# A change to a kernel

A Trainium2 kernel in raw Bass. Each change is traced through the code before it is run; then its result is given, and at the end why.

## The inputs

From the reference program:

~~~python
kernel_name = 'mk_gps_d1_gnn_r8_8fad8c'
~~~

The reference program's inputs, by name, type and shape:

~~~text
x: float32 [6250, 256]
src: int32 [200000]
dst: int32 [200000]
L0_gnn_W0: float32 [256, 256]
L0_gnn_att_src0: float32 [4, 64]
L0_gnn_att_dst0: float32 [4, 64]
L0_gnn_bias0: float32 [256]
L0_gnn_ln_g0: float32 [256]
L0_gnn_ln_b0: float32 [256]
L0_gnn_W1: float32 [256, 256]
L0_gnn_att_src1: float32 [4, 64]
L0_gnn_att_dst1: float32 [4, 64]
L0_gnn_bias1: float32 [256]
L0_gnn_ln_g1: float32 [256]
L0_gnn_ln_b1: float32 [256]
L0_gnn_W2: float32 [256, 256]
L0_gnn_att_src2: float32 [1, 256]
L0_gnn_att_dst2: float32 [1, 256]
L0_gnn_bias2: float32 [256]
L0_gnn_ln_g2: float32 [256]
L0_gnn_ln_b2: float32 [256]
L0_mix_Wqkv: float32 [768, 256]
L0_mix_ln1_g: float32 [256]
L0_mix_ln1_b: float32 [256]
L0_mix_W1: float32 [256, 256]
L0_mix_b1: float32 [256]
L0_mix_W2: float32 [256, 256]
L0_mix_b2: float32 [256]
L0_mix_ln2_g: float32 [256]
L0_mix_ln2_b: float32 [256]
L0_ffn_gamma: float32 [256]
L0_ffn_beta: float32 [256]
L0_ffn_Wr: float32 [256, 8]
L0_ffn_br: float32 [8]
L0_ffn_W1: float32 [8, 256, 512]
L0_ffn_b1: float32 [8, 512]
L0_ffn_W2: float32 [8, 512, 256]
L0_ffn_b2: float32 [8, 256]
~~~

## The kernel

This version passes the check below. Parts that the changes do not touch are left out, as marked.

~~~python
from contextlib import ExitStack
from itertools import zip_longest
import concourse.bass as bass
from concourse import mybir
F32 = mybir.dt.float32
BF16 = mybir.dt.bfloat16
I32 = mybir.dt.int32
ALU = mybir.AluOpType
ACT = mybir.ActivationFunctionType
AX = mybir.AxisListType
P = 128
N = 6250
C = 256
E = 200000
NB = -(-N // P)
TAIL = N - (NB - 1) * P
NPAD = NB * P
H = 4
D = C // H
RW = C + H
GE = 2 * P
TG = -(-E // GE)
WG = 8
# ... lines 24 to 27 left out
TC = -(-(TG + 1) // P)
# ... lines 29 to 31 left out
RING = 4
ROWS_SEEN = "a node block is at most NB - 1, as the walk clamps it"
class Chain:
    def __init__(self, eng, sem, base=0):
        self.eng, self.sem, self.base, self.n = eng, sem, base, 0
    def add(self, ins):
        ins.then_inc(self.sem, 1)
        self.n += 1
    def wait(self):
        self.eng.wait_ge(self.sem, self.base + self.n)
    def link(self, ins):
        self.add(ins)
        self.wait()
# ... lines 45 to 47 left out
class Phase:
# ... lines 49 to 58 left out
    def sb(self, name, shape, dt=F32):
        return self.ctx.enter_context(self.nc.sbuf_tensor(f"{self.name}_{name}", shape, dt))
    def ps(self, name, shape, dt=F32):
        return self.ctx.enter_context(self.nc.psum_tensor(f"{self.name}_{name}", shape, dt))
    def sem(self, name):
        self.sems.append(self.nc.alloc_semaphore(f"{self.name}_{name}"))
        return self.sems[-1]
    def block(self):
        return self.ctx.enter_context(self.nc.Block())
# ... lines 68 to 93 left out
        last = ph.sb("last", [P, GC, 2, P])
# ... lines 95 to 115 left out
        block = ph.block()
        rowT = -(-NG // 2)
        assert rowT <= 512
        flat = dr["dst_pad"].rearrange("t e -> (t e)")
# ... lines 120 to 208 left out
            ch.link(v.tensor_copy(st["words"][:, :], wordS[:, :]))
# ... lines 210 to 253 left out
def broadcast_row(vec):
    return vec.rearrange("(a n) -> a n", a=1).broadcast_to([P, vec.shape[0]])
# ... lines 256 to 262 left out
TILE_RING = 4
def over_ring(eng, step):
    assert NB % TILE_RING == 1
    for slot in range(TILE_RING):
        step(0, slot, False)
    with eng.Fori(1, NB // TILE_RING) as i:
        for slot in range(TILE_RING):
# ... lines 270 to 277 left out
def is_zero(i):
    return isinstance(i, int) and i == 0
def node_phase(nc, layer, st, io, dr):
    first, final = layer == 0, layer == 3
    acc, ADM, own = st["acc"], st["ADM"], st["own"]
    with Phase(nc, f"node{layer}") as ph:
        X = ph.sb("X", [P, TILE_RING, C])
        rows = ph.sb("rows", [P, TILE_RING, RW])
        prev = ph.sb("prev", [P, TILE_RING, C])
        mix = ph.sb("mix", [P, TILE_RING, C])
        O = ph.sb("O", [P, TILE_RING, C])
        Hn = ph.sb("Hn", [P, TILE_RING, C])
        hT = ph.sb("hT", [P, TILE_RING, 2, P])
# ... lines 291 to 298 left out
        WT = ph.sb("WT", [P, 2, C])
# ... lines 300 to 305 left out
        psA = [ph.ps(f"psA{k}", [P, 512]) for k in range(2)]
# ... lines 307 to 313 left out
        w_turned = ph.sem("w_turned")
        wT_ready = ph.sem("wT_ready")
# ... lines 316 to 332 left out
        block = ph.block()
# ... lines 334 to 501 left out
            def step(i, slot, last):
                following = iter(()) if last else gather_in(i + (slot + 1) // TILE_RING, (slot + 1) % TILE_RING, False)
                for _ in zip_longest(following, finish(i, slot, last)):
                    pass
# ... lines 506 to 568 left out
def edge_phase(nc, layer, st, dr):
    acc, ADM, ident, iota = st["acc"], st["ADM"], st["ident"], st["iota"]
    srcT, relT, lastT, words, rises = (st[n] for n in ("srcT", "relT", "lastT", "words", "rises"))
# ... lines 572 to 574 left out
    with Phase(nc, f"edges{layer}") as ph:
# ... lines 576 to 590 left out
        before = ph.sb("before", [P, H, WG])
        after = ph.sb("after", [P, H, WG])
# ... lines 593 to 610 left out
        gathered = [ph.sem(f"gathered{r}") for r in range(RING)]
# ... lines 612 to 632 left out
        summed = ph.sem("summed")
# ... lines 634 to 638 left out
        block = ph.block()
# ... lines 640 to 653 left out
        def exists(i, r, ahead):
            return not isinstance(i, int) or r + ahead < RING
# ... lines 656 to 664 left out
        def _(sp):
            def step(i, r, last):
                w = 4 * i + r
                sp.wait_ge(ran, w + 1)
                sp.dma_start(reset[:, r, :], dr["reset"].rearrange("g h j e -> (g h j) e")[bass.ds(w * S3, S3), :]
                             ).then_inc(reset_in[r], 16)
            over_windows(sp, step)
        @block.gpsimd
        def _(g):
            def step(i, r, last):
                w = 4 * i + r
                g.wait_ge(index_ready, w + 1)
                wait_apart(g, summed, WG * (w + 1), passed_pool)
                for s in range(WS):
                    g.indirect_dma_start(G[r][:, s, :], None, dr["rows"],
                                         bass.IndirectOffsetOnAxis(index[r][:, s:s + 1], 0)).then_inc(gathered[r], 16)
# ... lines 681 to 750 left out
        def _(pe):
# ... lines 752 to 783 left out
            def sums(w, r, groups):
                for g in groups:
# ... lines 786 to 793 left out
                    mm.then_inc(summed, 1)
# ... lines 795 to 803 left out
            def step(i, r, last):
                w = 4 * i + r
# ... lines 806 to 821 stand in the diff
        @block.vector
        def _(v):
            v.sem_inc(ran, RING)
            v.sem_inc(diff_ready, 2)
            v.sem_inc(added, BANKS)
            v.tensor_copy(identb[:, :], ident[:, :]).then_inc(consts, 1)
# ... lines 828 to 830 left out
            def onehots(w, r, c, again=True):
                if again and c == 0:
                    v.wait_ge(ohf_ready, 2 * (w - 2) + 2)
                rel = relT[:, bass.ds(w * WG + 2 * c, 2), :].rearrange("p g j -> p (g j)")
                v.tensor_tensor(OHb[r % 2][:, 4 * c:4 * c + 4, :], iota[:, :].unsqueeze(1).broadcast_to([P, 4, P]),
                                rel.unsqueeze(2).broadcast_to([P, 4, P]), ALU.is_equal).then_inc(oh_ready, 1)
            STEPS = 21
            def step_of(ch, ins):
                ch.add(ins)
                yield
                ch.wait()
            def split(ch, x, to, left, sem):
# ... lines 843 to 845 left out
                v.tensor_tensor(to[2], left, to[1], ALU.subtract).then_inc(sem, 1)
# ... lines 847 to 867 left out
            def maxima(w, r, ch):
# ... lines 869 to 874 left out
                flat = [t[:, :, :].rearrange("p h g -> p (h g)") for t in (here, before, after)]
# ... lines 876 to 908 left out
            def weigh(w, r, c):
                v.wait_ge(weights_ready, w + 1)
                g4 = G[r][:, 4 * c:4 * c + 4, :].rearrange("p s (h f) -> p (s h) f", h=H)
                v.tensor_tensor(g4[:, :, 0:D], g4[:, :, 0:D], g4[:, :, D:D + 1].broadcast_to([P, 4 * H, D]), ALU.mult
                                ).then_inc(weighed, 1)
            def fade_sums(w, b):
# ... lines 915 to 917 left out
                v.tensor_tensor(a, a, fade[:, :].unsqueeze(2).broadcast_to([P, H, D + 1]), ALU.mult).then_inc(faded, 1)
            def add(w, g, b):
                v.wait_ge(summed, WG * w + g + 1 + WG * RING)
# ... lines 921 to 926 left out
            for w in range(2):
                for c in range(4):
                    onehots(w, w, c, False)
            ch = scan(0, 0, 0)
            assert len(list(first_stage(0, 0, ch))) == 21
            def step(i, r, last):
                w = 4 * i + r
                n = (r + 1) % RING
                more = exists(i, r, 2)
# ... lines 936 to 984 stand in the diff
    with Phase(nc, name) as ph:
        stats = ph.sb("stats", [P, NB, 6])
# ... lines 987 to 999 left out
        block = ph.block()
        @block.sync
        def _(sp):
            if gain is not None:
                for n, vec in enumerate((gain, offset)):
                    sp.dma_start(vecs[:, n, :], broadcast_row(vec)).then_inc(vecs_in, 16)
        @block.gpsimd
        def _(g):
            g.memset(eps[:, :], LN_EPS).then_inc(eps_set, 1)
        @block.scalar
        def _(a):
            a.wait_ge(eps_set, 1)
            a.wait_ge(moments, NB)
            a.activation(sd[:, :], mv[:, :, 1], ACT.Sqrt, bias=eps[:, :]).then_inc(sd_ready, 1)
# ... lines 1014 to 1037 left out
def move_tiles(nc, name, to, of):
# ... lines 1039 to 1041 left out
        block = ph.block()
# ... lines 1043 to 1045 left out
        def _(v):
            if len(of.shape) == 2 and of.shape[0] == N:
                v.memset(to[:, NB - 1, :], 0.0).then_inc(cleared, 1)
# ... lines 1049 to 1061 left out
GH = P // M_D
def turn_weights(nc, name, w_dram, out, ident):
    rows = w_dram.shape[0]
    with Phase(nc, name) as ph:
        w = ph.sb("w", [P, rows // P, C])
        ps = [ph.ps(f"ps{k}", [P, 512]) for k in range(2)]
# ... lines 1068 to 1070 left out
        block = ph.block()
        @block.sync
        def _(sp):
            sp.dma_start(w[:, :, :], w_dram.rearrange("(r p) c -> p r c", p=P)).then_inc(w_in, 16)
        @block.tensor
        def _(pe):
            pe.wait_ge(w_in, 16)
            for r in range(rows // P):
                if r >= 2:
                    pe.wait_ge(copied, r - 1)
                for k in range(2):
                    mm = pe.transpose(ps[r % 2][:, k * P:(k + 1) * P], w[:, r, k * P:(k + 1) * P], ident[:, :])
                mm.then_inc(turned, 1)
        @block.vector
        def _(v):
            for r in range(rows // P):
                v.wait_ge(turned, r + 1)
                v.tensor_copy(out[:, :, r * P:(r + 1) * P], ps[r % 2][:, 0:C].rearrange("p (k o) -> p k o", k=2)
                              ).then_inc(copied, 1)
            v.wait_ge(copied, rows // P)
def tile_of(t, b):
    return t[:, bass.ds(b, 1), :].rearrange("p a c -> p (a c)")
def stage_tiles(g, buf, stage, staged, turned):
    def step(i, half, last):
        b = 2 * i + half
        g.wait_ge(turned, b + 1)
        g.tensor_copy(stage[:, half, :], tile_of(buf, b)).then_inc(staged, 1)
    over_tiles(g, step)
def turn_tile(pe, stage, half, ps, ident):
# ... lines 1100 to 1106 stand in the diff
        stage = ph.sb("stage", [P, 2, C])
        xs = ph.sb("xs", [P, 2, C])
        low = ph.sb("low", [P, 2, C])
# ... lines 1110 to 1112 left out
        psA = [ph.ps(f"psA{k}", [P, 512]) for k in range(2)]
        psK = [ph.ps(f"psK{k}", [P, 512]) for k in range(2)]
        psV = [ph.ps(f"psV{k}", [P, 512]) for k in range(2)]
        staged = ph.sem("staged")
        turned = ph.sem("turned")
        xT_ready = ph.sem("xT_ready")
# ... lines 1119 to 1121 left out
        v_ready = ph.sem("v_ready")
        kp_ready = ph.sem("kp_ready")
        outer = ph.sem("outer")
# ... lines 1125 to 1133 stand in the diff
        @block.tensor
        def _(pe):
            for s in (turned, kv_ready, outer):
                pe.sem_inc(s, 2)
            pe.wait_ge(ones_set, 1)
            def keys_values(b, half):
                pe.wait_ge(staged, b + 1)
                pe.wait_ge(xT_ready, b + 1)
                turn_tile(pe, stage, half, psA[half], ident).then_inc(turned, 1)
                pe.wait_ge(xT_ready, b + 3)
# ... lines 1144 to 1208 left out
def mix_queries(nc, st, XN, WT, KV):
    ident = st["ident"]
    with Phase(nc, "queries") as ph:
        stage = ph.sb("stage", [P, 2, C])
        xs = ph.sb("xs", [P, 2, C])
# ... lines 1214 to 1218 left out
        psA = [ph.ps(f"psA{k}", [P, 512]) for k in range(2)]
        psQ = [ph.ps(f"psQ{k}", [P, 512]) for k in range(2)]
        psT = [ph.ps(f"psT{k}", [P, 512]) for k in range(2)]
        staged = ph.sem("staged")
        turned = ph.sem("turned")
        xT_ready = ph.sem("xT_ready")
# ... lines 1225 to 1231 left out
        block = ph.block()
        KW = P + GH
        @block.gpsimd
        def _(g):
            stage_tiles(g, XN, stage, staged, turned)
# ... lines 1237 to 1259 left out
            def step(i, half, last):
                b = 2 * i + half
                if not last:
                    queries(b + 1, 1 - half)
                reads(b, half)
# ... lines 1265 to 1307 left out
            def step(i, half, last):
                b = 2 * i + half
                if not last:
                    feature(b + 1, 1 - half)
                result(b, half)
            over_tiles(v, step)
            v.wait_ge(mixed, NB + 2)
def mix_mlp(nc, st, io, XN, W1T, W2T):
    ident = st["ident"]
    with Phase(nc, "mlp") as ph:
        stage = ph.sb("stage", [P, 2, C])
        xs = ph.sb("xs", [P, 2, C])
        hs = ph.sb("hs", [P, 2, C])
        b1 = ph.sb("b1", [P, 2])
        b2 = ph.sb("b2", [P, C])
        t = ph.sb("t", [P, 2, C])
        psA = [ph.ps(f"psA{k}", [P, 512]) for k in range(2)]
        psH = [ph.ps(f"psH{k}", [P, 512]) for k in range(2)]
        psY = [ph.ps(f"psY{k}", [P, 512]) for k in range(2)]
        biases_in = ph.sem("biases_in")
        staged = ph.sem("staged")
        turned = ph.sem("turned")
        xT_ready = ph.sem("xT_ready")
        hidden = ph.sem("hidden")
        gelu_ready = ph.sem("gelu_ready")
        y_ready = ph.sem("y_ready")
        biased = ph.sem("biased")
        added = ph.sem("added")
        block = ph.block()
        @block.sync
        def _(sp):
            with nc.allow_non_contiguous_dma(reason="256 words, once"):
                sp.dma_start(b1[:, :], io["mix_b1"].rearrange("(k p) -> p k", p=P)).then_inc(biases_in, 16)
            sp.dma_start(b2[:, :], broadcast_row(io["mix_b2"])).then_inc(biases_in, 16)
        @block.gpsimd
        def _(g):
            stage_tiles(g, XN, stage, staged, turned)
        @block.tensor
        def _(pe):
            for s in (turned, hidden, y_ready):
                pe.sem_inc(s, 2)
            def up(b, half):
# ... lines 1350 to 1359 left out
            def down(b, half):
                pe.wait_ge(gelu_ready, b + 3)
                pe.wait_ge(biased, b + 1)
                for k in range(2):
                    mm = pe.matmul(psY[half][:, 0:C], hs[:, half, k * P:(k + 1) * P], W2T[:, k, :],
                                   start=(k == 0), stop=(k == 1))
                mm.then_inc(y_ready, 1)
            up(0, 0)
            def step(i, half, last):
                b = 2 * i + half
                if not last:
                    up(b + 1, 1 - half)
                down(b, half)
            over_tiles(pe, step)
        @block.scalar
        def _(a):
# ... lines 1376 to 1378 left out
            def turn(b, half):
# ... lines 1380 to 1383 left out
            def step(i, half, last):
# ... lines 1385 to 1387 left out
                a.wait_ge(hidden, b + 3)
                a.wait_ge(y_ready, b + 1)
                for g in range(2):
                    ins = a.activation(hs[:, half, g * P:(g + 1) * P], psH[half][:, g * P:(g + 1) * P], ACT.Gelu,
                                       bias=b1[:, g:g + 1])
                ins.then_inc(gelu_ready, 1)
            over_tiles(a, step)
        @block.vector
        def _(v):
            v.sem_inc(biased, 2)
            v.sem_inc(added, 1)
            v.wait_ge(biases_in, 32)
            def step(i, half, last):
                b = 2 * i + half
                v.wait_ge(y_ready, b + 3)
                v.wait_ge(added, b + 1)
                v.tensor_tensor(t[:, half, :], psY[half][:, 0:C], b2[:, :], ALU.add).then_inc(biased, 1)
                v.wait_ge(biased, b + 3)
                v.wait_ge(staged, b + 1)
                v.tensor_tensor(tile_of(XN, b), tile_of(XN, b), t[:, half, :], ALU.add).then_inc(added, 1)
            over_tiles(v, step)
            v.wait_ge(added, NB + 1)
# ... lines 1410 to 1417 stand in the diff
        xs = ph.sb("xs", [P, 2, C])
        Wr = ph.sb("Wr", [P, 2, EX])
        br = ph.sb("br", [P, EX])
        lg = ph.sb("lg", [P, NB, EX])
        top = ph.sb("top", [P, NB, 8])
# ... lines 1423 to 1438 stand in the diff
        found = ph.sem("found")
        chain = ph.sem("chain")
        gap_ready = ph.sem("gap_ready")
        exp_ready = ph.sem("exp_ready")
        block = ph.block()
        @block.sync
# ... lines 1445 to 1453 stand in the diff
                pe.sem_inc(s, 2)
            pe.wait_ge(router_in, 32)
# ... lines 1456 to 1462 stand in the diff
                for k in range(2):
                    mm = pe.matmul(psL[half][:, 0:EX], xs[:, half, k * P:(k + 1) * P], Wr[:, k, :],
# ... lines 1465 to 1481 stand in the diff
        @block.vector
        def _(v):
            v.sem_inc(biased, 2)
            v.wait_ge(router_in, 32)
            def step(i, half, last):
                b = 2 * i + half
                v.wait_ge(logits, b + 3)
                v.tensor_tensor(tile_of(lg, b), psL[half][:, 0:EX], br[:, :], ALU.add).then_inc(biased, 1)
# ... lines 1490 to 1496 left out
            v.tensor_tensor(gap[:, :], top[:, :, 1], top[:, :, 0], ALU.subtract).then_inc(gap_ready, 1)
            v.wait_ge(found, NB)
            ch = Chain(v, chain)
            ch.link(v.tensor_copy(topf[:, :, :], topi[:, :, 0:2]))
            v.wait_ge(exp_ready, 1)
            ch.link(v.tensor_scalar(den[:, :], w[:, :, 1], 1.0, None, ALU.add))
            ch.link(v.reciprocal(den[:, :], den[:, :]))
            ch.add(v.tensor_copy(w[:, :, 0], den[:, :]))
            ch.link(v.tensor_tensor(w[:, :, 1], w[:, :, 1], den[:, :], ALU.mult))
            places = iota[:, 0:EX].unsqueeze(1).broadcast_to([P, NB, EX])
# ... lines 1507 to 1670 stand in the diff
        st = {"ident": sb("ident", [P, P]), "iota": sb("iota", [P, P])}
        with ExitStack() as inner:
            def sbi(name, shape, dt=F32):
                return inner.enter_context(nc.sbuf_tensor(name, shape, dt))
            for n in ("srcT", "relT", "lastT"):
                st[n] = sbi(n, [P, NG, 2])
            st["words"] = sbi("words", [P, NW], I32)
            st["rises"] = sbi("rises", [P, NW, 2, H * WG], BF16)
            prepare_walk(nc, io["src"], io["dst"], st, dr)
            with ExitStack() as mx:
                XN = mx.enter_context(nc.sbuf_tensor("XN", [P, NB, C], F32))
                WT = mx.enter_context(nc.sbuf_tensor("WT", [P, 2, 3 * C], F32))
                W1T = mx.enter_context(nc.sbuf_tensor("W1T", [P, 2, C], F32))
                W2T = mx.enter_context(nc.sbuf_tensor("W2T", [P, 2, C], F32))
                KV = mx.enter_context(nc.sbuf_tensor("KV", [P, 2, P + GH], F32))
                turn_weights(nc, "turn_qkv", io["mix_Wqkv"], WT, st["ident"])
                turn_weights(nc, "turn_w1", io["mix_W1"], W1T, st["ident"])
# ... lines 1688 to 1694 stand in the diff
                normalize_tiles(nc, "norm_mix2", XN, io["mix_ln2_g"], io["mix_ln2_b"])
                move_tiles(nc, "store_mix", dr["mix"], XN)
            st["acc"] = sbi("acc", [P, NB, RW])
            st["ADM"] = sbi("ADM", [P, NB, 2 * H])
            st["own"] = sbi("own", [P, NB, H])
            node_phase(nc, 0, st, io, dr)
# ... lines 1701 to 1714 stand in the diff
_INS = ["x", "src", "dst"] + _GNN + _MIX + _FFN
def kernel(**inputs):
    import numpy as _np
# ... lines 1718 to 1720 left out
    arrays, io = {}, {}
    for name in _INS:
# ... lines 1723 to 1725 left out
        io[short] = nc.dram_tensor(f"in_{name}", a.shape, mybir.dt.from_np(a.dtype), kind="ExternalInput").ap()
# ... lines 1727 to 1730 left out
~~~

## The check

Each version is built for the chip and then run in the instruction-level simulator with its race detector on. The run must end, and the outputs must be finite and agree with the reference within bounds. A version can fail by a data race, a semaphore race, a deadlock, NaN or inf, wrong values, a read of memory that it has not written, or a refusal by the build. The simulator fills memory that was never written with NaN and refuses most reads of bytes that still belong to an earlier tile.

## Change 1, to the kernel above

~~~diff
--- before.py
+++ after.py
@@ -806,16 +806,17 @@
                 n = (r + 1) % RING
                 if not last:
                     turn_run(w + 1)
-                sums(w, r, range(0, 3))
+                sums(w, r, range(0, 1))
                 if not last:
                     segments(w + 1, n)
-                sums(w, r, range(3, 6))
+                sums(w, r, range(1, 4))
                 if exists(i, r, 2):
                     turn_scores(w + 2, r)
+                if exists(i, r, 2):
                     turn_onehots(w + 2, r, 0)
                 if not last:
                     spread(w + 1, n)
-                sums(w, r, range(6, WG))
+                sums(w, r, range(4, 8))
                 if exists(i, r, 2):
                     turn_onehots(w + 2, r, 1)
             over_windows(pe, step)
@@ -936,49 +937,39 @@
                 stage = iter(())
                 if not last:
                     stage = first_stage(w + 1, n, scan(w + 1, i + (r + 1) // RING, n))
+                def first(steps):
+                    for _ in range(steps):
+                        next(stage, None)
                 this = blocks_of(v, w)
                 weigh(w, r, 0)
-                next(stage, None)
+                first(5)
+                weigh(w, r, 1)
                 b = next(this)
                 fade_sums(w, b)
-                next(stage, None)
-                weigh(w, r, 1)
-                next(stage, None)
+                first(2)
                 add(w, 0, b)
-                next(stage, None)
+                first(2)
+                if more:
+                    onehots(w + 2, r, 0)
+                first(2)
                 add(w, 1, next(this))
-                next(stage, None)
+                first(2)
+                if more:
+                    onehots(w + 2, r, 1)
+                first(2)
+                if more:
+                    onehots(w + 2, r, 2)
+                first(2)
                 weigh(w, r, 2)
                 add(w, 2, next(this))
-                next(stage, None)
+                first(4)
+                weigh(w, r, 3)
                 add(w, 3, next(this))
-                next(stage, None)
-                if more:
-                    onehots(w + 2, r, 0)
-                next(stage, None)
-                weigh(w, r, 3)
-                next(stage, None)
-                if more:
-                    onehots(w + 2, r, 1)
-                next(stage, None)
                 add(w, 4, next(this))
-                next(stage, None)
-                next(stage, None)
-                if more:
-                    onehots(w + 2, r, 2)
-                next(stage, None)
-                add(w, 5, next(this))
-                next(stage, None)
-                next(stage, None)
-                next(stage, None)
-                next(stage, None)
                 if more:
                     onehots(w + 2, r, 3)
-                next(stage, None)
-                add(w, 6, next(this))
-                for _ in stage:
-                    pass
-                add(w, 7, next(this))
+                for g in range(5, WG):
+                    add(w, g, next(this))
             over_windows(v, step)
             v.wait_ge(added, WG * NW + BANKS)
 def normalize_tiles(nc, name, buf, gain, offset):
@@ -1100,7 +1091,7 @@
     for k in range(2):
         mm = pe.transpose(ps[:, k * P:(k + 1) * P], stage[:, half, k * P:(k + 1) * P], ident[:, :])
     return mm
-def mix_keys(nc, st, XN, WT, KV):
+def mix_keys(nc, st, XN, WT, KV, xslot):
     ident = st["ident"]
     VW = P + 2
     with Phase(nc, "keys") as ph:
@@ -1125,9 +1116,21 @@
         ones_set = ph.sem("ones_set")
         cleared = ph.sem("cleared")
         kv_out = ph.sem("kv_out")
+        zeros = ph.sb("zeros", [P, 8 * C])
+        zeros_set = ph.sem("zeros_set")
+        slots_cleared = ph.sem("slots_cleared")
         block = ph.block()
+        @block.sync
+        def _(sp):
+            sp.wait_ge(zeros_set, 1)
+            for t in range(0, NT, 8):
+                k = min(8, NT - t)
+                sp.dma_start(xslot[t * P:(t + k) * P, :].rearrange("(p k) c -> p (k c)", p=P), zeros[:, 0:k * C]
+                             ).then_inc(slots_cleared, 16)
+            sp.wait_ge(slots_cleared, 16 * (-(-NT // 8)))
         @block.gpsimd
         def _(g):
+            g.memset(zeros[:, :], 0.0).then_inc(zeros_set, 1)
             g.memset(v1[:, :, :, P:VW], 1.0).then_inc(ones_set, 1)
             g.memset(KV[:, :, :], 0.0).then_inc(cleared, 1)
             stage_tiles(g, XN, stage, staged, turned)
@@ -1410,8 +1413,8 @@
 EX = 8
 FH = 512
 HC = FH // P
-GT = 4
-def route(nc, st, io, XN, xT, wts):
+NT = (2 * N + EX * (P - 1)) // P
+def route(nc, st, io, XN, W1, W2, b1, b2, wts, slots, owner, dr):
     ident, iota = st["ident"], st["iota"]
     with Phase(nc, "route") as ph:
         stage = ph.sb("stage", [P, 2, C])
@@ -1423,16 +1426,38 @@
         topi = ph.sb("topi", [P, NB, 8], mybir.dt.uint32)
         topf = ph.sb("topf", [P, NB, 2])
         gap = ph.sb("gap", [P, NB])
-        w = ph.sb("w", [P, NB, 2])
+        w = wts
+        upper = ph.sb("upper", [P, P])
+        upperb = ph.sb("upperb", [P, P], BF16)
+        onesb = ph.sb("onesb", [P, P], BF16)
+        valid = ph.sb("valid", [P, 1])
+        chosen = ph.sb("chosen", [P, EX, NB], BF16)
+        go_on = ph.sb("go_on", [P, EX, NB])
+        total = ph.sb("total", [P, EX, NB])
+        upto = ph.sb("upto", [P, EX, NB])
+        place = ph.sb("place", [P, EX, NB])
+        tilesF = ph.sb("tilesF", [P, EX])
+        tilesI = ph.sb("tilesI", [P, EX], I32)
+        ends = ph.sb("ends", [P, EX])
+        starts = ph.sb("starts", [P, EX])
+        slotF = ph.sb("slotF", [P, 2, NB])
+        ownerF = ph.sb("ownerF", [P, NT])
         den = ph.sb("den", [P, NB])
         pick = ph.sb("pick", [P, 2, NB, EX])
         psA = [ph.ps(f"psA{k}", [P, 512]) for k in range(2)]
         psL = [ph.ps(f"psL{k}", [P, 512]) for k in range(2)]
+        psR = ph.ps("psR", [P, 512])
+        psC = ph.ps("psC", [P, 512])
         router_in = ph.sem("router_in")
         staged = ph.sem("staged")
         turned = ph.sem("turned")
         xT_ready = ph.sem("xT_ready")
-        kept = ph.sem("kept")
+        shapes = ph.sem("shapes")
+        chosen_ready = ph.sem("chosen_ready")
+        ranked = ph.sem("ranked")
+        slots_ready = ph.sem("slots_ready")
+        scattered = ph.sem("scattered")
+        experts_in = ph.sem("experts_in")
         logits = ph.sem("logits")
         biased = ph.sem("biased")
         topped = ph.sem("topped")
@@ -1445,9 +1470,29 @@
         def _(sp):
             sp.dma_start(Wr[:, :, :], io["ffn_Wr"].rearrange("(k p) e -> p k e", p=P)).then_inc(router_in, 16)
             sp.dma_start(br[:, :], broadcast_row(io["ffn_br"])).then_inc(router_in, 16)
+            for e in range(EX):
+                sp.dma_start(W1[:, e, :, :], io["ffn_W1"][e].rearrange("(k p) f -> p k f", p=P)).then_inc(experts_in, 16)
+                sp.dma_start(W2[:, e, :, :], io["ffn_W2"][e].rearrange("(c p) o -> p c o", p=P)).then_inc(experts_in, 16)
+                sp.dma_start(b1[:, e, :], broadcast_row(io["ffn_b1"][e])).then_inc(experts_in, 16)
+                sp.dma_start(b2[:, e, :], broadcast_row(io["ffn_b2"][e])).then_inc(experts_in, 16)
+            sp.wait_ge(experts_in, 16 * 4 * EX)
         @block.gpsimd
         def _(g):
+            g.memset(upper[:, :], 1.0).then_inc(shapes, 1)
+            g.memset(valid[:, :], 1.0).then_inc(shapes, 1)
+            g.wait_ge(shapes, 2)
+            g.affine_select(out=upper[:, :], in_=upper[:, :], compare_op=ALU.is_ge, fill=0.0,
+                            base=-1, pattern=[[1, P]], channel_multiplier=-1).then_inc(shapes, 1)
+            g.affine_select(out=valid[:, :], in_=valid[:, :], compare_op=ALU.is_ge, fill=0.0,
+                            base=TAIL - 1, pattern=[[0, 1]], channel_multiplier=-1).then_inc(shapes, 1)
             stage_tiles(g, XN, stage, staged, turned)
+            g.wait_ge(slots_ready, 2)
+            for b in range(NB):
+                n = TAIL if b == NB - 1 else P
+                for k in range(2):
+                    g.indirect_dma_start(dr["xslot"], bass.IndirectOffsetOnAxis(slots[0:n, k, b:b + 1], 0),
+                                         XN[0:n, b, :], None).then_inc(scattered, 16)
+            g.wait_ge(scattered, 16 * 2 * NB)
         @block.tensor
         def _(pe):
             for s in (turned, logits):
@@ -1456,7 +1501,7 @@
             def step(i, half, last):
                 b = 2 * i + half
                 pe.wait_ge(staged, b + 1)
-                pe.wait_ge(kept, b - 1 + 2)
+                pe.wait_ge(xT_ready, b + 1)
                 turn_tile(pe, stage, half, psA[half], ident).then_inc(turned, 1)
                 pe.wait_ge(xT_ready, b + 3)
                 pe.wait_ge(biased, b + 1)
@@ -1465,17 +1510,18 @@
                                    start=(k == 0), stop=(k == 1))
                 mm.then_inc(logits, 1)
             over_tiles(pe, step)
+            pe.wait_ge(chosen_ready, 1)
+            flat = chosen[:, :, :].rearrange("p e b -> p (e b)")
+            pe.matmul(psR[:, 0:EX * NB], upperb[:, :], flat, start=True, stop=True)
+            pe.matmul(psC[:, 0:EX * NB], onesb[:, :], flat, start=True, stop=True).then_inc(ranked, 1)
         @block.scalar
         def _(a):
             a.sem_inc(xT_ready, 2)
-            a.sem_inc(kept, 2)
             def step(i, half, last):
                 b = 2 * i + half
                 a.wait_ge(turned, b + 3)
                 a.wait_ge(logits, b + 1)
                 a.activation(xs[:, half, :], psA[half][:, 0:C], ACT.Copy).then_inc(xT_ready, 1)
-                a.activation(xT[:, :, bass.ds(b * P, P)], psA[half][:, 0:C].rearrange("p (k t) -> p k t", k=2), ACT.Copy
-                             ).then_inc(kept, 1)
             over_tiles(a, step)
             a.wait_ge(gap_ready, 1)
             a.activation(w[:, :, 1], gap[:, :], ACT.Exp).then_inc(exp_ready, 1)
@@ -1507,164 +1553,232 @@
             for k in range(2):
                 ch.add(v.tensor_tensor(pick[:, k, :, :], places, topf[:, :, k:k + 1].broadcast_to([P, NB, EX]), ALU.is_equal))
             ch.wait()
+            v.wait_ge(shapes, 4)
             for k in range(2):
-                ch.add(v.tensor_tensor(pick[:, k, :, :], pick[:, k, :, :], w[:, :, k:k + 1].broadcast_to([P, NB, EX]), ALU.mult))
-            ch.wait()
-            ch.link(v.tensor_tensor(wts[:, :, :], pick[:, 0, :, :], pick[:, 1, :, :], ALU.add))
-def experts(nc, st, io, xT, wts, dr, out):
+                ch.add(v.tensor_scalar(pick[:, k, NB - 1, :], pick[:, k, NB - 1, :], valid[:, :], None, ALU.mult))
+            ch.add(v.tensor_copy(upperb[:, :], upper[:, :]))
+            ch.add(v.memset(onesb[:, :], 1.0))
+            ch.link(v.memset(go_on[:, :, 1:NB], 1.0))
+            ch.link(v.memset(go_on[:, :, 0:1], 0.0))
+            v.tensor_tensor(chosen[:, :, :].rearrange("p e b -> p b e"), pick[:, 0, :, :], pick[:, 1, :, :], ALU.add
+                            ).then_inc(chosen_ready, 1)
+            v.wait_ge(ranked, 1)
+            flat = [t[:, :, :].rearrange("p e b -> p (e b)") for t in (go_on, total, upto, place)]
+            ch.link(v.tensor_copy(flat[1], psC[:, 0:EX * NB]))
+            ch.link(v.tensor_tensor_scan(flat[2], flat[0], flat[1], 0.0, ALU.mult, ALU.add))
+            ch.link(v.tensor_scalar(tilesF[:, :], upto[:, :, NB - 1], float(P - 1), None, ALU.add))
+            ch.link(v.tensor_copy(tilesI[:, :], tilesF[:, :]))
+            ch.link(v.tensor_scalar(tilesI[:, :], tilesI[:, :], 7, None, ALU.arith_shift_right))
+            ch.link(v.tensor_copy(tilesF[:, :], tilesI[:, :]))
+            ch.link(v.tensor_tensor_scan(ends[:, :], go_on[:, 0, 1:EX + 1], tilesF[:, :], 0.0, ALU.mult, ALU.add))
+            ch.link(v.tensor_tensor(starts[:, :], ends[:, :], tilesF[:, :], ALU.subtract))
+            ch.link(v.tensor_scalar(starts[:, :], starts[:, :], float(P), None, ALU.mult))
+            ch.link(v.tensor_tensor(flat[3], flat[2], flat[1], ALU.subtract))
+            ch.link(v.tensor_tensor(flat[3], flat[3], psR[:, 0:EX * NB], ALU.add))
+            ch.link(v.tensor_tensor(place[:, :, :], place[:, :, :], starts[:, :].unsqueeze(2).broadcast_to([P, EX, NB]), ALU.add))
+            for k in range(2):
+                ch.link(v.tensor_tensor(pick[:, k, :, :], pick[:, k, :, :], place[:, :, :].rearrange("p e b -> p b e"), ALU.mult))
+                ch.link(v.tensor_reduce(slotF[:, k, :], pick[:, k, :, :], AX.X, ALU.add))
+                v.tensor_copy(slots[:, k, :], slotF[:, k, :]).then_inc(slots_ready, 1)
+            ch.link(v.tensor_scalar(ownerF[:, :], iota[:, 0:NT], ends[:, 0:1], None, ALU.is_ge))
+            for e in range(1, EX - 1):
+                ch.link(v.scalar_tensor_tensor(out=ownerF[:, :], in0=iota[:, 0:NT], scalar=ends[:, e:e + 1], in1=ownerF[:, :],
+                                               op0=ALU.is_ge, op1=ALU.add))
+            ch.link(v.tensor_copy(owner[:, :], ownerF[:, :]))
+def experts(nc, st, W1, W2, b1, b2, owner, dr):
     ident = st["ident"]
     with Phase(nc, "experts") as ph:
-        W1 = ph.sb("W1", [P, EX, 2, FH])
-        W2 = ph.sb("W2", [P, EX, HC, C])
-        b1 = ph.sb("b1", [P, EX, HC])
-        b2 = ph.sb("b2", [EX, C])
-        wst = ph.sb("wst", [P, GT, EX])
-        wT = ph.sb("wT", [EX, GT * P])
-        hT = ph.sb("hT", [P, 2, HC, GT * P])
-        Y = ph.sb("Y", [P, 2, GT, C])
-        X2 = ph.sb("X2", [P, 2, GT, C])
-        psH = [ph.ps(f"psH{k}", [P, 512]) for k in range(HC)]
-        psY = [ph.ps(f"psY{k}", [P, 512]) for k in range(GT)]
-        w1_in = ph.sem("w1_in")
-        w2_in = ph.sem("w2_in")
-        x2_in = [ph.sem(f"x2_in{k}") for k in range(2)]
-        staged = ph.sem("staged")
-        w_turned = ph.sem("w_turned")
-        wT_ready = ph.sem("wT_ready")
-        hidden = ph.sem("hidden")
-        gelu_ready = ph.sem("gelu_ready")
-        y_ready = ph.sem("y_ready")
-        y_read = ph.sem("y_read")
-        stored = ph.sem("stored")
-        y_out = [ph.sem(f"y_out{k}") for k in range(2)]
+        X = ph.sb("X", [P, TILE_RING, C])
+        xs = ph.sb("xs", [P, 2, C])
+        hid = ph.sb("hid", [P, 2, FH])
+        gel = ph.sb("gel", [P, 2, FH])
+        hT = ph.sb("hT", [P, 2, FH])
+        Y = ph.sb("Y", [P, TILE_RING, C])
+        psX = ph.ps("psX", [P, 2, C])
+        psH = [ph.ps(f"psH{k}", [P, 512]) for k in range(2)]
+        psT = [ph.ps(f"psT{k}", [P, 512]) for k in range(2)]
+        psY = [ph.ps(f"psY{k}", [P, 512]) for k in range(2)]
+        x_in = [ph.sem(f"x_in{k}") for k in range(TILE_RING)]
+        y_out = [ph.sem(f"y_out{k}") for k in range(TILE_RING)]
+        x_turned2 = ph.sem("x_turned2")
+        xs_ready2 = ph.sem("xs_ready2")
+        up2 = ph.sem("up2")
+        hid_ready2 = ph.sem("hid_ready2")
+        gel_ready2 = ph.sem("gel_ready2")
+        h_turned2 = ph.sem("h_turned2")
+        hT_ready2 = ph.sem("hT_ready2")
+        down2 = ph.sem("down2")
+        y_ready2 = ph.sem("y_ready2")
         block = ph.block()
-        FULL = NB // GT
-        assert NB % GT == 1 and FULL % 2 == 0
-        R = EX + 1
-        def over_groups(eng, step):
-            with eng.Fori(0, FULL // 2) as i:
-                step(i, 0, GT)
-                step(i, 1, GT)
-            step(FULL // 2, 0, 1)
+        assert NT % TILE_RING == 1
+        def over_slots(eng, step):
+            for slot in range(TILE_RING):
+                step(0, slot, False)
+            with eng.Fori(1, NT // TILE_RING) as i:
+                for slot in range(TILE_RING):
+                    step(i, slot, False)
+            step(NT // TILE_RING, 0, True)
+        def owner_of(eng, j):
+            return eng.value_load(owner[0:1, bass.ds(j, 1)], min_val=0, max_val=EX - 1)
         @block.sync
         def _(sp):
-            for e in range(EX):
-                sp.dma_start(W1[:, e, :, :], io["ffn_W1"][e].rearrange("(k p) f -> p k f", p=P)).then_inc(w1_in, 16)
-            with nc.allow_non_contiguous_dma(reason="4096 words, once"):
-                sp.dma_start(b1[:, :, :], io["ffn_b1"].rearrange("e (c p) -> p e c", p=P)).then_inc(w1_in, 16)
-            sp.dma_start(b2[:, :], io["ffn_b2"]).then_inc(w2_in, 16)
-            for e in range(EX):
-                sp.dma_start(W2[:, e, :, :], io["ffn_W2"][e].rearrange("(c p) o -> p c o", p=P)).then_inc(w2_in, 16)
-            def step(i, half, nt):
-                q = 2 * i + half
-                sp.wait_ge(stored, q + 1)
-                sp.dma_start(X2[:, half, 0:nt, :], dr["x2"][bass.ds(q * GT * P, nt * P), :].rearrange("(t p) c -> p t c", p=P)
-                             ).then_inc(x2_in[half], 16)
-            over_groups(sp, step)
+            def step(i, slot, last):
+                j = TILE_RING * i + slot
+                if not is_zero(i):
+                    sp.wait_ge(x_turned2, j - 1)
+                sp.dma_start(X[:, slot, :], dr["xslot"][bass.ds(j * P, P), :]).then_inc(x_in[slot], 16)
+            over_slots(sp, step)
         @block.gpsimd
         def _(g):
-            g.sem_inc(stored, 2)
-            def step(i, half, nt):
-                q = 2 * i + half
-                g.wait_ge(w_turned, q + 1)
-                g.tensor_copy(wst[:, 0:nt, :], wts[:, bass.ds(q * GT, nt), :]).then_inc(staged, 1)
-                g.wait_ge(y_read, (q + 1) * R * GT + 1 if nt == GT else q * R * GT + R + 1)
-                if nt == GT:
-                    g.dma_start(out[bass.ds(q * GT * P, GT * P), :].rearrange("(t p) c -> p t c", p=P), Y[:, half, :, :]
-                                ).then_inc(y_out[half], 16)
-                else:
-                    g.dma_start(out[(NB - 1) * P:N, :], Y[0:TAIL, half, 0, :]).then_inc(y_out[half], 16)
-                g.wait_ge(y_out[half], 16 * (i + 1))
-                g.sem_inc(stored, 1)
-            over_groups(g, step)
+            def step(i, slot, last):
+                j = TILE_RING * i + slot
+                g.wait_ge(y_ready2, j + 3)
+                g.dma_start(dr["yslot"][bass.ds(j * P, P), :], Y[:, slot, :]).then_inc(y_out[slot], 16)
+            over_slots(g, step)
+            for slot in range(TILE_RING):
+                g.wait_ge(y_out[slot], 16 * (NT // TILE_RING + (slot == 0)))
         @block.tensor
         def _(pe):
-            pe.sem_inc(w_turned, 1)
-            pe.sem_inc(y_ready, 1)
-            pe.wait_ge(w1_in, 16 * (EX + 1))
-            pe.wait_ge(w2_in, 16 * (EX + 1))
-            def step(i, half, nt):
-                q = 2 * i + half
-                h0 = q * EX * HC
-                y0 = q * R * GT + 1
-                def up(e):
-                    for c in range(HC):
-                        pe.wait_ge(gelu_ready, h0 + e * HC + c + 1)
-                        if e == 0:
-                            pe.wait_ge(wT_ready, q + 1)
-                        for k in range(2):
-                            mm = pe.matmul(psH[c][:, 0:nt * P], W1[:, e, k, c * P:(c + 1) * P],
-                                           xT[:, k, bass.ds(q * GT * P, nt * P)], start=(k == 0), stop=(k == 1))
-                        mm.then_inc(hidden, 1)
-                def down(e):
-                    pe.wait_ge(gelu_ready, h0 + (e + 2) * HC)
-                    for t in range(nt):
-                        pe.wait_ge(y_read, y0 + (e + 1) * nt + t + 1 - nt)
-                        for c in range(HC):
-                            mm = pe.matmul(psY[t][:, 0:C], hT[:, e % 2, c, t * P:(t + 1) * P], W2[:, e, c, :],
-                                           start=(c == 0), stop=(c == HC - 1))
-                        mm.then_inc(y_ready, 1)
-                pe.wait_ge(staged, q + 1)
-                pe.wait_ge(gelu_ready, h0 + HC)
-                for t in range(nt):
-                    mm = pe.transpose(psH[0][0:EX, t * P:(t + 1) * P], wst[:, t, :], ident[:, :])
-                mm.then_inc(w_turned, 1)
-                pe.wait_ge(wT_ready, q + 1)
-                pe.wait_ge(y_read, y0)
-                for t in range(nt):
-                    pe.matmul(psY[t][:, 0:C], wT[:, t * P:(t + 1) * P], b2[:, :], start=True, stop=True).then_inc(y_ready, 1)
-                up(0)
-                for e in range(1, EX):
-                    up(e)
-                    down(e - 1)
-                down(EX - 1)
-            over_groups(pe, step)
+            for s in (x_turned2, up2, h_turned2, down2):
+                pe.sem_inc(s, 2)
+            def turn_x(i, slot):
+                j = TILE_RING * i + slot
+                pe.wait_ge(x_in[slot], 16 * (i + 1))
+                pe.wait_ge(xs_ready2, j + 1)
+                for k in range(2):
+                    mm = pe.transpose(psX[:, slot % 2, k * P:(k + 1) * P], X[:, slot, k * P:(k + 1) * P], ident[:, :])
+                mm.then_inc(x_turned2, 1)
+            def up(j, slot, e):
+                pe.wait_ge(xs_ready2, j + 3)
+                pe.wait_ge(hid_ready2, j + 1)
+                for k in range(2):
+                    mm = pe.matmul(psH[slot % 2][:, :], xs[:, slot % 2, k * P:(k + 1) * P],
+                                   W1[:, bass.ds(e, 1), k, :].rearrange("p a f -> p (a f)"), start=(k == 0), stop=(k == 1))
+                mm.then_inc(up2, 1)
+            def turn_h(j, slot):
+                pe.wait_ge(gel_ready2, j + 3)
+                pe.wait_ge(hT_ready2, j + 1)
+                for c in range(HC):
+                    mm = pe.transpose(psT[slot % 2][:, c * P:(c + 1) * P], gel[:, slot % 2, c * P:(c + 1) * P], ident[:, :])
+                mm.then_inc(h_turned2, 1)
+            def down(j, slot, e):
+                pe.wait_ge(hT_ready2, j + 3)
+                pe.wait_ge(y_ready2, j + 1)
+                for c in range(HC):
+                    mm = pe.matmul(psY[slot % 2][:, 0:C], hT[:, slot % 2, c * P:(c + 1) * P],
+                                   W2[:, bass.ds(e, 1), c, :].rearrange("p a o -> p (a o)"), start=(c == 0), stop=(c == HC - 1))
+                mm.then_inc(down2, 1)
+            turn_x(0, 0)
+            turn_x(0, 1)
+            up(0, 0, owner_of(pe, 0))
+            def step(i, slot, turn):
+                j = TILE_RING * i + slot
+                up(j + 1, slot + 1, owner_of(pe, j + 1))
+                turn_h(j, slot)
+                if turn:
+                    turn_x(i + (slot + 2) // TILE_RING, (slot + 2) % TILE_RING)
+                down(j, slot, owner_of(pe, j))
+            for slot in range(TILE_RING):
+                step(0, slot, True)
+            with pe.Fori(1, NT // TILE_RING - 1) as i:
+                for slot in range(TILE_RING):
+                    step(i, slot, True)
+            for slot in range(TILE_RING):
+                step(NT // TILE_RING - 1, slot, slot < TILE_RING - 1)
+            turn_h(NT - 1, 0)
+            down(NT - 1, 0, owner_of(pe, NT - 1))
         @block.scalar
         def _(a):
-            a.sem_inc(gelu_ready, HC)
-            a.wait_ge(w1_in, 16 * (EX + 1))
-            def step(i, half, nt):
-                q = 2 * i + half
-                h0 = q * EX * HC
-                y0 = q * R * GT + 1
-                a.wait_ge(w_turned, q + 2)
-                a.wait_ge(y_ready, y0)
-                a.activation(wT[:, 0:nt * P], psH[0][0:EX, 0:nt * P], ACT.Copy).then_inc(wT_ready, 1)
-                for e in range(EX):
-                    if e >= 2:
-                        a.wait_ge(y_ready, y0 + e * nt)
-                    for c in range(HC):
-                        a.wait_ge(hidden, h0 + e * HC + c + 1)
-                        a.activation(hT[:, e % 2, c, 0:nt * P], psH[c][:, 0:nt * P], ACT.Gelu, bias=b1[:, e, c:c + 1]
-                                     ).then_inc(gelu_ready, 1)
-            over_groups(a, step)
+            a.sem_inc(xs_ready2, 2)
+            a.sem_inc(gel_ready2, 2)
+            def copy_x(i, slot):
+                j = TILE_RING * i + slot
+                a.wait_ge(x_turned2, j + 3)
+                a.wait_ge(up2, j + 1)
+                a.activation(xs[:, slot % 2, :], psX[:, slot % 2, :], ACT.Copy).then_inc(xs_ready2, 1)
+            def gelu(i, slot):
+                j = TILE_RING * i + slot
+                a.wait_ge(hid_ready2, j + 3)
+                a.wait_ge(h_turned2, j + 1)
+                a.activation(gel[:, slot % 2, :], hid[:, slot % 2, :], ACT.Gelu).then_inc(gel_ready2, 1)
+            copy_x(0, 0)
+            def step(i, slot, last):
+                if not last:
+                    copy_x(i + (slot + 1) // TILE_RING, (slot + 1) % TILE_RING)
+                gelu(i, slot)
+            over_slots(a, step)
         @block.vector
         def _(v):
-            v.sem_inc(y_read, 1)
-            def step(i, half, nt):
-                q = 2 * i + half
-                y0 = q * R * GT + 1
-                v.wait_ge(x2_in[half], 16 * (i + 1))
-                v.wait_ge(stored, q + 1)
-                for e in range(-1, EX):
-                    for t in range(nt):
-                        v.wait_ge(y_ready, y0 + (e + 1) * nt + t + 1)
-                        y = Y[:, half, t, :]
-                        if e < 0:
-                            ins = v.tensor_tensor(y, psY[t][:, 0:C], X2[:, half, t, :], ALU.add)
-                        else:
-                            v.wait_ge(y_read, y0 + e * nt + t + 1)
-                            ins = v.scalar_tensor_tensor(out=y, in0=psY[t][:, 0:C],
-                                                         scalar=wts[:, bass.ds(q * GT + t, 1), e:e + 1].rearrange("p a b -> p (a b)"),
-                                                         in1=y, op0=ALU.mult, op1=ALU.add)
-                        ins.then_inc(y_read, 1)
-            over_groups(v, step)
+            for s in (hid_ready2, hT_ready2, y_ready2):
+                v.sem_inc(s, 2)
+            def bias(j, slot, e):
+                v.wait_ge(up2, j + 3)
+                v.wait_ge(gel_ready2, j + 1)
+                v.tensor_tensor(hid[:, slot % 2, :], psH[slot % 2][:, :],
+                                b1[:, bass.ds(e, 1), :].rearrange("p a f -> p (a f)"), ALU.add).then_inc(hid_ready2, 1)
+            def copy_h(j, slot):
+                v.wait_ge(h_turned2, j + 3)
+                v.wait_ge(down2, j + 1)
+                v.tensor_copy(hT[:, slot % 2, :], psT[slot % 2][:, :]).then_inc(hT_ready2, 1)
+            def result(i, j, slot, e):
+                v.wait_ge(down2, j + 3)
+                if not is_zero(i):
+                    v.wait_ge(y_out[slot], 16 * i)
+                v.tensor_tensor(Y[:, slot, :], psY[slot % 2][:, 0:C],
+                                b2[:, bass.ds(e, 1), :].rearrange("p a o -> p (a o)"), ALU.add).then_inc(y_ready2, 1)
+            bias(0, 0, owner_of(v, 0))
+            def step(i, slot, last):
+                j = TILE_RING * i + slot
+                if not last:
+                    bias(j + 1, slot + 1, owner_of(v, j + 1))
+                copy_h(j, slot)
+                result(i, j, slot, owner_of(v, j))
+            over_slots(v, step)
+def combine(nc, wts, slots, dr, out):
+    with Phase(nc, "combine") as ph:
+        X2 = ph.sb("X2", [P, NB, C])
+        Y = ph.sb("Y", [P, TILE_RING, 2, C])
+        x2_in = ph.sem("x2_in")
+        gathered = [ph.sem(f"gathered{k}") for k in range(TILE_RING)]
+        first = ph.sem("first")
+        summed = ph.sem("summed")
+        stored = ph.sem("stored")
+        block = ph.block()
+        @block.gpsimd
+        def _(g):
+            for b in range(NB):
+                if b >= TILE_RING:
+                    g.wait_ge(summed, b - TILE_RING + 1)
+                for k in range(2):
+                    n = TAIL if b == NB - 1 else P
+                    g.indirect_dma_start(Y[0:n, b % TILE_RING, k, :], None, dr["yslot"],
+                                         bass.IndirectOffsetOnAxis(slots[0:n, k, b:b + 1], 0)).then_inc(gathered[b % TILE_RING], 16)
+        @block.vector
+        def _(v):
+            v.wait_ge(x2_in, 16)
+            for b in range(NB):
+                n = TAIL if b == NB - 1 else P
+                v.wait_ge(gathered[b % TILE_RING], 32 * (b // TILE_RING + 1))
+                for k in range(2):
+                    if k == 1:
+                        v.wait_ge(first, b + 1)
+                    v.scalar_tensor_tensor(out=X2[0:n, b, :], in0=Y[0:n, b % TILE_RING, k, :], scalar=wts[0:n, b, k:k + 1],
+                                           in1=X2[0:n, b, :], op0=ALU.mult, op1=ALU.add).then_inc(summed if k else first, 1)
+        @block.sync
+        def _(sp):
+            sp.dma_start(X2[:, :, :], dr["x2"].rearrange("(b p) c -> p b c", p=P)).then_inc(x2_in, 16)
+            for b in range(NB):
+                n = TAIL if b == NB - 1 else P
+                sp.wait_ge(summed, b + 1)
+                sp.dma_start(out[b * P:b * P + n, :], X2[0:n, b, :]).then_inc(stored, 16)
+            sp.wait_ge(stored, 16 * NB)
 def build(nc, io, out):
     def dram(name, shape, dt=F32):
         return nc.dram_tensor(name, shape, dt, kind="Internal").ap()
     dr = {"src_pad": dram("src_pad", (TG + 1, GE), I32), "dst_pad": dram("dst_pad", (TG + 1, GE), I32),
           "reset": dram("reset", (NG, H, 2, P), BF16), "rows": dram("rows", (NPAD, RW)),
-          "h": dram("h", (NPAD, C)), "mix": dram("mix", (NPAD, C)), "x2": dram("x2", (NPAD, C))}
+          "h": dram("h", (NPAD, C)), "mix": dram("mix", (NPAD, C)), "x2": dram("x2", (NPAD, C)),
+          "xslot": dram("xslot", (NT * P, C)), "yslot": dram("yslot", (NT * P, C))}
     with ExitStack() as ctx:
         def sb(name, shape, dt=F32):
             return ctx.enter_context(nc.sbuf_tensor(name, shape, dt))
@@ -1688,7 +1802,7 @@
                 turn_weights(nc, "turn_w2", io["mix_W2"], W2T, st["ident"])
                 move_tiles(nc, "load_x", XN, io["x"])
                 normalize_tiles(nc, "norm_x", XN, None, None)
-                mix_keys(nc, st, XN, WT, KV)
+                mix_keys(nc, st, XN, WT, KV, dr["xslot"])
                 mix_queries(nc, st, XN, WT, KV)
                 normalize_tiles(nc, "norm_mix1", XN, io["mix_ln1_g"], io["mix_ln1_b"])
                 mix_mlp(nc, st, io, XN, W1T, W2T)
@@ -1701,14 +1815,21 @@
             for layer in range(3):
                 edge_phase(nc, layer, st, dr)
                 node_phase(nc, layer + 1, st, io, dr)
-        xT = sb("xT", [P, 2, NPAD])
-        wts = sb("wts", [P, NB, EX])
-        with nc.sbuf_tensor("XF", [P, NB, C], F32) as XF:
-            move_tiles(nc, "load_x2", XF, dr["x2"])
-            normalize_tiles(nc, "norm_x2", XF, None, None)
-            normalize_tiles(nc, "norm_ffn", XF, io["ffn_gamma"], io["ffn_beta"])
-            route(nc, st, io, XF, xT, wts)
-        experts(nc, st, io, xT, wts, dr, out)
+        wts = sb("wts", [P, NB, 2])
+        slots = sb("slots", [P, 2, NB], I32)
+        owner = sb("owner", [P, NT], I32)
+        with ExitStack() as ffn:
+            W1 = ffn.enter_context(nc.sbuf_tensor("W1", [P, EX, 2, FH], F32))
+            W2 = ffn.enter_context(nc.sbuf_tensor("W2", [P, EX, HC, C], F32))
+            b1 = ffn.enter_context(nc.sbuf_tensor("b1", [P, EX, FH], F32))
+            b2 = ffn.enter_context(nc.sbuf_tensor("b2", [P, EX, C], F32))
+            with nc.sbuf_tensor("XF", [P, NB, C], F32) as XF:
+                move_tiles(nc, "load_x2", XF, dr["x2"])
+                normalize_tiles(nc, "norm_x2", XF, None, None)
+                normalize_tiles(nc, "norm_ffn", XF, io["ffn_gamma"], io["ffn_beta"])
+                route(nc, st, io, XF, W1, W2, b1, b2, wts, slots, owner, dr)
+            experts(nc, st, W1, W2, b1, b2, owner, dr)
+        combine(nc, wts, slots, dr, out)
 _GNN = [f"L0_gnn_{n}{layer}" for layer in range(3) for n in ("W", "att_src", "att_dst", "bias", "ln_g", "ln_b")]
 _MIX = [f"L0_mix_{n}" for n in ("Wqkv", "ln1_g", "ln1_b", "W1", "b1", "W2", "b2", "ln2_g", "ln2_b")]
 _FFN = [f"L0_ffn_{n}" for n in ("gamma", "beta", "Wr", "br", "W1", "b1", "W2", "b2")]
~~~

### Trace

1. Hunks in order.
- Edge PE step: `sums` regrouped to 0..1, 1..4, 4..8. Touches `summed`.
- Edge DVE step: `first(steps)` replaces single `next(stage)`; `weigh`, `add`, `onehots` reordered; the final drain loop goes.
- `mix_keys` gains `zeros` [P, 2048], `zeros_set`, `slots_cleared` and DMAs clearing `xslot`.
- `NT`; `route` gains tiles, `psR`, `psC`, expert loads, a scatter to `xslot`, slot arithmetic; `kept` and `xT` go.
- `experts` rewritten: `psX` [P, 2, C], two each of `psH`, `psT`, `psY`, nine `*2` semaphores.
- New `combine`; `build` gains `xslot`, `yslot`, `slots`, `owner`, and hoists W1, W2, b1, b2.

2. Constants. NB = 49, TAIL = 106. NT = (12500 + 1016) // 128 = 105, and 105 % 4 = 1, so the assert holds. EX·NB = 392 ≤ 512 for `psR` and `psC`. `iota[:, 0:NT]` lies inside 128 columns.

3. Edge DVE stage count. 5+2+2+2+2+2+2+4 = 21 calls, equal to the asserted 21 yields. Does dropping `for _ in stage: pass` lose anything? The 21st call stops at the 21st yield, so any code after it would not be emitted. The body of `first_stage` is left out.

4. Edge ordering. PE `sums(w, r, range(1, 4))` comes before `turn_scores` and `spread`. DVE issues `weigh(w, r, 2)` after 17 stage steps and `weigh(w, r, 3)` after 21. Each `weigh` covers 4 subtiles, that is two groups, so groups 1..3 need weigh 0 and 1, issued after 5 stage steps. Groups 4..7 need weigh 2 and 3 and follow `spread`. The waits inside `sums`, `segments`, `spread` and `first_stage` are left out, so a cycle can be neither shown nor excluded.

5. `mix_keys` clear. t = 0: rows 0..1023, k = 8; t = 104: k = 1, rows 13312..13439 = the end of `xslot`. 14 DMAs, wait 16·14 = 224. The read of `zeros` is closed by `sp.wait_ge(zeros_set, 1)`. Every padding row that `experts` later loads is written.

6. SBUF in `route`, per partition. W1 32 KiB, W2 32 KiB, b1 16 KiB, b2 8 KiB, XF 49 KiB: 137 KiB. Phase tiles: stage and xs 4 KiB, lg, top, topi 4.6 KiB, pick 3 KiB, four [EX, NB] fp32 tiles 6 KiB, the rest about 4 KiB. About 160 KiB, far under the limit. PSUM: 2 + 2 + 2 = 6 banks.

7. `route` PE wait. `pe.wait_ge(xT_ready, b + 1)` with preload 2: b = 0, 1 pass at once; b = 2 needs 3, the copy of tile 0 out of `psA[0]`. That copy is now the only reader, so the reuse is guarded.

8. `route` GpSimd and DVE neighbours. Both memsets precede `g.wait_ge(shapes, 2)`; DVE waits `shapes` 4 before reading `valid` and `upper`. The `ch.link` on the `go_on` memset waits for all earlier adds, so `chosen` reads finished `pick`. Can the later write `pick * place` overtake that read? `v.wait_ge(ranked, 1)` follows PE, which followed `chosen_ready`: ordered. `upper` keeps j − p − 1 ≥ 0, so `psR` counts earlier partitions. `place` = starts + earlier blocks + earlier partitions, unique per assignment. `go_on[:, 0, 1:9]` is all ones. Each PSUM read has one PSUM operand. `owner` counts ends[0..6] ≤ j, range 0..7. The Trainium skill does not say whether `arith_shift_right` on an I32 tile with this immediate builds.

9. Scatter. `g.wait_ge(slots_ready, 2)` needs both increments. 98 DMAs, wait 16·98 = 1568, rows disjoint.

10. `experts` PSUM. `psX` is 2·256·4 = 2048 bytes per partition, one bank's size, holding both halves. The total is 1 + 6 = 7 banks. The Trainium skill, PSUM — Partial Sum Buffer, states that a TensorE write and a ScalarE read on one bank and quadrant collide even at disjoint columns. The question: is a write of one half ordered against a read of the other?

11. First trips. Preloads are 2. PE `turn_x(0, 0)`: `x_in[0]` ≥ 16, `xs_ready2` ≥ 1, writes half 0, `x_turned2` becomes 3. PE `turn_x(0, 1)`: `x_in[1]` ≥ 16 and `pe.wait_ge(xs_ready2, j + 1)` = 2, met by the preload alone; it writes half 1. ACT `copy_x(0, 0)`: `x_turned2` ≥ 3 and `up2` ≥ 1, then reads half 0. The copy is released by the first turn only. The second turn waits for nothing from the copy, whose increment makes 3. Both touch all 128 partitions of the same bank. No line orders them.

12. Middle trip, j = 50. PE runs `up(51)` with `xs_ready2` ≥ 54, meaning copies 0..51 done, then `turn_x` of 52. Copy 52 needs `x_turned2` ≥ 55, turn 52. Copy 53 needs turn 53, issued after `up(52)`, which needs copy 52. So the steady state is ordered, and the conflict of step 11 is confined to the prologue pair. The last turn is at i = 25, slot 2: tile 104; slot 3 has `turn` false.

13. X ring. `sp.wait_ge(x_turned2, j - 1)`: j = 4 needs 3, turn 0 done; j = 104 needs 103, turn 100. Closed. `x_in[0]` reaches 16·27 = 432 = 16·(26+1).

14. Cycles in `experts`. ACT order copy0, copy1, gelu0, copy2. Copy2 needs turn 2, which follows `up(1)` and `turn_h(0)`. `up(1)` needs copy1 and `hid_ready2` ≥ 2; `turn_h(0)` needs gelu0, which needs bias0. DVE order bias0, bias1, copy_h0, result0; bias1 needs `up2` ≥ 4, issued before `turn_h(0)`. All met. Y: `v.wait_ge(y_out[slot], 16 * i)` guards reuse; final waits are 432 and 416. `psH`, `psT`, `psY` each alternate whole banks, guarded by their `j + 1` waits.

15. `combine`. `gathered[slot]` is waited at the full 32 per round; the next round issues only after `summed` ≥ b − 3, which follows that wait. `first` orders the two updates of `X2`. Whether `x2` rows past N are written lies in left-out lines; `move_tiles` loads the same tensor.

16. Forecast. The first fault in program order could sit in the edge phase (steps 3 and 4), but it rests on unprinted lines and is only possible, as is a refusal by the build at the shift. The printed lines show one fault: `turn_x(0, 1)` writing `psX` half 1 with no order against `copy_x(0, 0)` reading half 0 of the same bank. The order is missing on every schedule; actual overlap in time depends on when the second load lands, which leaves some room for a pass. A PSUM bank conflict is expected in `experts`.

Verdict before the run: it fails with a data race (chance of passing: 27 in 100).

### Result

The version failed with a data race.

~~~text
PsumBankConflict: PSUM bank conflict (core 0): Activation READ(experts_psX) and the earlier PE WRITE(experts_psX) both use PSUM bank 0, partitions 0-31, and nothing orders them: the earlier instruction is PE instruction #42577 and engine Activation is only synchronized with PE instructions through #42575.
Prior Instruction I-25925 :  PE Matmult out=[dt.float32@experts_psX_set+384:[[512, 128], [1, 128]]] in=[dt.float32@ident_set:[[128, 128], [1, 128]], dt.float32@experts_X_set+384:[[1024, 128], [1, 128]]] start_tensor_calc=True stop_tensor_calc=True is_transpose=True tile_size=(128, 128) tile_position=(0, 0)  update:S[experts_x_turned2]++1
Current Instruction I-26943 : ACT Activation wait:S[experts_up2]>=1 out=[dt.float32@experts_xs_set:[[512, 128], [1, 256]]] in=[dt.float32@experts_psX_set:[[512, 128], [1, 256]], 0, 1, 0] func=ActivationFunctionType.Copy  update:S[experts_xs_ready2]++1
~~~

## Trying a fix

Step 11 found it. Prior I-25925, PE #42577, writes `psX` at +384, the second transpose of `turn_x(0, 1)`; current I-26943 is `copy_x(0, 0)`. ACT is synchronized only through #42575. The repair puts `up(0, ...)`, which waits for that copy, before the second turn.

~~~diff
--- before.py
+++ after.py
@@ -1670,6 +1670,6 @@
                 mm.then_inc(down2, 1)
             turn_x(0, 0)
+            up(0, 0, owner_of(pe, 0))
             turn_x(0, 1)
-            up(0, 0, owner_of(pe, 0))
             def step(i, slot, turn):
                 j = TILE_RING * i + slot
~~~

`up(0)` waits for `xs_ready2` at 3, so copy 0 is finished before the second turn writes the shared bank; later turns already follow such a wait. No cycle appears: copy 0 needs turn 0 and preloads, and copy 1 needs turn 1, issued before `up(1)`. No semaphore total or PSUM space changes. What remains is a hidden fault in later trips, `combine` or the reference comparison, which the first run may not have reached. Chance of passing: 84 in 100.

The patched version passed the check.

The run confirms that with `up(0, ...)` before `turn_x(0, 1)` the check passes; nothing was run on a chip. The patch cures the fault: the missing order is now supplied by `up`'s wait for `xs_ready2` at 3. The second turn can no longer run beside the first copy, which is the overlap that the shared bank forbids. Both halves keep one bank, and the printed lines show no other unordered pair of accesses to it.

## Why change 1 failed

The rule comes from the Trainium skill, PSUM — Partial Sum Buffer: two engines must be kept apart per bank and quadrant, even at disjoint columns. Before the change `experts` had no `psX`. Its shared transpose bank `psH[0]` was safe because `w_turned` rose only after the last transpose of a group, and PE waited for `gelu_ready` before those transposes and for `wT_ready` before its next write there.

On a chip (not run), an overlap of the two would, by that page, raise `PSUM_COLLISION` and mostly give the reader wrong data.

The trace in hindsight. The forecast was right, by the real cause. Steps 10 and 11 decided it. Steps 3, 4 and 15 rested on left-out lines, and step 8 left the `arith_shift_right` build open. The patched version differs from the failing one only in the place of `turn_x(0, 1)` and passed, so in the simulator these doubts are settled: the edge reordering, the dropped drain loop, the shift and the `x2` padding rows cause no failure. Step 16's room for a pass through timing did not exist, since the message reports the missing order itself.

To carry over. When a PSUM double buffer is one tensor of at most 2 KiB per partition, both halves can share a bank, so check every access to one half, read or write, against every access by another engine to the other half in the same quadrants. Do this first in the prologue, where preloaded semaphores meet the waits.
